# A change to a kernel

A Trainium2 kernel in Tile for eight cores. Each change is traced through the code before it is run; then its result is given, and at the end why.

## The inputs

From the reference program:

~~~python
kernel_name = 'mk_seq_preln_d1_jaxref_r4_9c2d89'
~~~

The reference program's inputs, by name, type and shape, before any split over the cores:

~~~text
L0_attn_x: bfloat16 [2, 2048, 256]
L0_attn_W_qkv_v: bfloat16 [64, 256]
L0_attn_W_qkv_u: bfloat16 [768, 64]
L0_attn_W_o_v: bfloat16 [64, 256]
L0_attn_W_o_u: bfloat16 [256, 64]
L0_ffn_gate_w: bfloat16 [8, 256]
L0_ffn_expert_bias: bfloat16 [8]
L0_ffn_w_up: bfloat16 [8, 352, 256]
L0_ffn_w_down: bfloat16 [8, 256, 352]
L0_ffn_shared_w_up: bfloat16 [352, 256]
L0_ffn_shared_w_down: bfloat16 [256, 352]
~~~

## The kernel

This version passes the check below.

~~~python
from concourse import mybir
import concourse.bass as bass
from concourse.masks import make_identity
from concourse.kernels.custom_comms.mesh import tile_mesh_allgather_device
BF = mybir.dt.bfloat16
F32 = mybir.dt.float32
ALU = mybir.AluOpType
AF = mybir.ActivationFunctionType
AX = mybir.AxisListType
C = 256
H = 16
E = 8
HID = 352
HP = 384
NS = 64
EPS = 1e-5
SHIFT = 65.0
LO, HI = 1e-30, 1e30
PF = None
GROUP = [list(range(8))]
def input_shard_spec():
    return {
        "L0_attn_x": ("core_a", ("core_b", "hbm"), None),
        "L0_ffn_w_up": (("core_a", "core_b", "hbm"), None, None),
        "L0_ffn_w_down": (("core_a", "core_b", "hbm"), None, None),
    }
def kernel(tc, ins, outs):
    nc = tc.nc
    x = ins["L0_attn_x"]
    of = outs[0][:, :, :].flatten_outer_dims()
    with (
        tc.sbuf_pool(name="const", bufs=1) as cp,
        tc.sbuf_pool(name="work", bufs=2) as wp,
        tc.sbuf_pool(name="pp", bufs=7) as pp,
        tc.psum_pool(name="sc", bufs=1) as scp,
        tc.psum_pool(name="yp", bufs=1) as ypp,
        tc.psum_pool(name="ms", bufs=2) as msp,
    ):
        nc.scalar.preload_act_table_set("natural_log_exp_and_others")
        xs = cp.tile([128, 4, C], BF, name="xs")
        wqv_n = cp.tile([64, C], BF, name="wqv_n")
        nc.sync.dma_start(out=wqv_n[:], in_=ins["L0_attn_W_qkv_v"][:, :])
        nc.sync.dma_start(out=xs[:], in_=x[0, :, :].rearrange("(t p) f -> p t f", p=128))
        wqu_n = cp.tile([128, 6, 2, 64], BF, name="wqu_n")
        for d in range(2):
            nc.sync.dma_start(
                out=wqu_n[:, :, d, :], in_=ins["L0_attn_W_qkv_u"].rearrange("(a p) r -> p a r", p=128))
        up_n = cp.tile([128, 2, 3, C], BF, name="up_n")
        dn_n = cp.tile([128, 2, 2, HP], BF, name="dn_n")
        for i, (u, d) in enumerate((
                (ins["L0_ffn_w_up"][0], ins["L0_ffn_w_down"][0]),
                (ins["L0_ffn_shared_w_up"], ins["L0_ffn_shared_w_down"]))):
            nc.sync.dma_start(out=up_n[:, i, 0:2, :], in_=u[0:256, :].rearrange("(a p) f -> p a f", p=128))
            nc.sync.dma_start(out=up_n[0:96, i, 2, :], in_=u[256:352, :])
            nc.sync.dma_start(out=dn_n[:, i, :, 0:HID], in_=d[:, :].rearrange("(a p) f -> p a f", p=128))
        wov_n = cp.tile([64, C], BF, name="wov_n")
        nc.sync.dma_start(out=wov_n[:], in_=ins["L0_attn_W_o_v"][:, :])
        wou_n = cp.tile([128, 2, 64], BF, name="wou_n")
        nc.sync.dma_start(out=wou_n[:], in_=ins["L0_attn_W_o_u"].rearrange("(a p) r -> p a r", p=128))
        gw_n = cp.tile([8, C], BF, name="gw_n")
        nc.sync.dma_start(out=gw_n[:], in_=ins["L0_ffn_gate_w"][:, :])
        eb = cp.tile([128, E], BF, name="eb")
        nc.sync.dma_start(out=eb[:], in_=ins["L0_ffn_expert_bias"][:].unsqueeze(0).broadcast_to([128, E]))
        ident = cp.tile([128, 128], BF, name="ident")
        make_identity(nc, ident[:])
        epsc = cp.tile([128, 1], F32, name="epsc")
        nc.vector.memset(epsc[:], EPS)
        negm = cp.tile([128, 128], BF, name="negm")
        nc.vector.memset(negm[:], -1.0 / C)
        wz = cp.tile([128, 512], BF, name="wz")
        nc.vector.memset(wz[:], 0.0)
        wqp = cp.tile([128, 4, 4, 32], BF, name="wqp")
        wkp = cp.tile([128, 4, 4, 32], BF, name="wkp")
        nc.vector.memset(wqp[:], 0.0)
        nc.vector.memset(wkp[:], 0.0)
        ind = cp.tile([128, 1], F32, name="ind")
        nc.vector.memset(ind[:], 0.0)
        for j in range(4):
            nc.vector.memset(ind[32 * j:32 * j + 1, :], 1.0)
        ksbd = cp.tile([128, 4, 4, NS], BF, name="ksbd")
        qbd = cp.tile([128, 4, 4, 4, 128], BF, name="qbd")
        nc.vector.memset(qbd[:, 0, :, :, :], 0.0)
        msel = cp.tile([128, 4, 4, 4, 32], BF, name="msel")
        nc.gpsimd.memset(msel[:, 0, :, :, :], 0.0)
        nc.gpsimd.memset(ksbd[:], 0.0)
        va = cp.tile([128, 16, H, 18], BF, name="va")
        nc.gpsimd.memset(va[:, :, :, 16:18], 1.0)
        nc.gpsimd.memset(up_n[96:128, :, 2, :], 0.0)
        nc.gpsimd.memset(dn_n[:, :, :, HID:HP], 0.0)
        def rf(i, n=1):
            return scp.tile([128, n * 512], F32, name=f"s{i}_{n}", offset=2048 * i)
        def rb(i):
            return scp.tile([128, 1024], BF, name=f"b{i}", offset=2048 * i)
        def ms_bf():
            return msp.tile([128, 1024], BF, name="msb", tag="ms")
        def ms_f():
            return msp.tile([128, 512], F32, name="msf", tag="ms")
        wqvT = cp.tile([128, 2, 64], BF, name="wqvT")
        wrow = cp.tile([128, 64], BF, name="wrow")
        wvT = cp.tile([128, C], BF, name="wvT")
        wovT = cp.tile([128, 2, 64], BF, name="wovT")
        wouT = cp.tile([64, C], BF, name="wouT")
        gwT = cp.tile([128, 2, E], BF, name="gwT")
        pw = ypp.tile([128, 512], F32, name="pw", tag="yp")
        def warm(n):
            for _ in range(n):
                nc.tensor.matmul(pw[:], negm[:], wz[:], start=True, stop=True)
        head = tc.manual_schedule(engines={mybir.EngineType.PE, mybir.EngineType.Activation, mybir.EngineType.DVE})
        head.__enter__()
        warm(4)
        stats = cp.tile([128, 4, 6], F32, name="stats")
        mv = cp.tile([128, 4, 2], F32, name="mv")
        lnv = cp.tile([128, 4], F32, name="lnv")
        rstd = cp.tile([128, 4], F32, name="rstd")
        hw = cp.tile([128, 4, 64], F32, name="hw")
        hl = cp.tile([128, 4, 2, 64], BF, name="hl")
        hT = cp.tile([128, 512], BF, name="hT")
        xT = cp.tile([128, 4, 2, 128], BF, name="xT")
        ps = rb(4)
        for k in range(2):
            nc.tensor.transpose(ps[:, k * 64:(k + 1) * 64], wqv_n[:, k * 128:(k + 1) * 128], ident[0:64, 0:64])
        nc.scalar.copy(wqvT[:].rearrange("p k r -> p (k r)"), ps[:, 0:128])
        for i in range(2):
            pst = rb(i)
            for t in (2 * i, 2 * i + 1):
                for k in range(2):
                    o = ((t - 2 * i) * 2 + k) * 128
                    nc.tensor.transpose(pst[:, o:o + 128], xs[:, t, k * 128:(k + 1) * 128], ident[:])
            if i == 0:
                ps = rf(3)
                for k in range(2):
                    nc.tensor.matmul(ps[:, 0:64], negm[:], wqvT[:, k, :], start=(k == 0), stop=(k == 1))
                nc.scalar.copy(wrow[:], ps[:, 0:64])
            nc.scalar.copy(xT[:, 2 * i:2 * i + 2, :, :].rearrange("p t k q -> p (t k q)"), pst[:, 0:512])
            for t in (2 * i, 2 * i + 1):
                nc.vector.bn_stats(stats[:, t, :], xs[:, t, :])
        for t in range(4):
            nc.vector.bn_aggr(mv[:, t, :], stats[:, t, :])
        nc.scalar.activation(lnv[:], mv[:, :, 1], AF.Ln, bias=epsc[:])
        nc.scalar.activation(rstd[:], lnv[:], AF.Exp, scale=-0.5)
        warm(1)
        ph = rf(3)
        for t in range(4):
            o = t * 64
            for k in range(2):
                nc.tensor.matmul(ph[:, o:o + 64], xT[:, t, k, :], wqvT[:, k, :], start=(k == 0), stop=False)
                nc.tensor.matmul(ph[:, o:o + 64], xT[:, t, k, :], wrow[:], start=False, stop=(k == 1))
        ps = rb(2)
        for a in range(6):
            nc.tensor.transpose(ps[:, a * 128:(a + 1) * 128], wqu_n[:, a, :, :].rearrange("p d r -> p (d r)"), ident[:])
        warm(2)
        nc.vector.tensor_tensor(hw[:], ph[:, 0:256].rearrange("p (t r) -> p t r", t=4),
                                rstd[:].unsqueeze(2).broadcast_to([128, 4, 64]), ALU.mult)
        nc.vector.tensor_copy(hl[:, :, 0, :], hw[:])
        nc.vector.tensor_tensor(hl[:, :, 1, :], hw[:], hl[:, :, 0, :], ALU.subtract)
        nc.vector.tensor_scalar(
            wqp[:, :, :, 1:17], ps[:, 0:256].rearrange("p (g j d) -> p g j d", g=4, j=4), 0.25, None, ALU.mult)
        nc.scalar.copy(wkp[:, :, :, 1:17], ps[:, 256:512].rearrange("p (g j d) -> p g j d", g=4, j=4))
        nc.scalar.copy(wvT[:], ps[:, 512:768])
        for i in range(2):
            pt2 = rb(i)
            for t in range(2):
                nc.tensor.transpose(pt2[:, t * 128:(t + 1) * 128], hl[:, 2 * i + t, :, :].rearrange("p a r -> p (a r)"), ident[:])
            (nc.scalar.copy if i else nc.vector.tensor_copy)(hT[:, i * 256:(i + 1) * 256], pt2[:, 0:256])
        warm(1)
        hall = cp.tile([128, 8, 512], BF, name="hall")
        tile_mesh_allgather_device(tc, hall[:], hT[:], "R p f -> S p R f", replica_groups=GROUP)
        for t in range(1, 4):
            nc.gpsimd.memset(qbd[:, t, :, :, :], 0.0)
            nc.gpsimd.memset(msel[:, t, :, :, :], 0.0)
        mneg = cp.tile([128, 4, H], F32, name="mneg")
        def q_raw(t, first=False):
            pq = [rf(4), rf(3)] if first else [ms_f()]
            n = 4 // len(pq)
            qc = wp.tile([128, 4, 128], BF, name="qc")
            for i, p in enumerate(pq):
                for g in range(n):
                    nc.tensor.matmul(p[:, g * 128:(g + 1) * 128], wqp[:, n * i + g, :, :], hT[:, t * 128:(t + 1) * 128], start=True, stop=True)
                (nc.scalar.copy if first and i == 0 else nc.vector.tensor_copy)(
                    qc[:, n * i:n * i + n, :], p[:, 0:n * 128].rearrange("p (g q) -> p g q", g=n))
            return qc
        def q_max(t, qc, hf):
            pss = ms_f()
            for g in (0, 1):
                nc.tensor.matmul(pss[:, g * 256:(g + 1) * 256], qc[:, 2 * hf + g, :], ksbd[:, 2 * hf + g, :, :], start=True, stop=True)
            nc.vector.tensor_reduce(mneg[:, t, 8 * hf:8 * hf + 8], pss[:, 0:512].rearrange("p (h s) -> p h s", h=8),
                                    axis=AX.X, op=ALU.max, negate=True)
            nc.vector.tensor_scalar(msel[:, t, 2 * hf:2 * hf + 2, :, 0], mneg[:, t, 8 * hf:8 * hf + 8].rearrange("p (g j) -> p g j", g=2),
                                    -SHIFT, None, ALU.add)
        def q_fin(t, g0, n, pq, cpy):
            one = bass.ds(t, 1)
            for g in range(g0, g0 + n):
                o = (g - g0) * 128
                nc.tensor.matmul(pq[:, o:o + 128], wqp[:, g, :, :], hT[:, bass.ds(t * 128, 128)], start=True, stop=False)
                nc.tensor.matmul(pq[:, o:o + 128], msel[:, one, g, :, :].rearrange("p o j d -> p (o j d)"), ident[:], start=False, stop=True)
            for j in range(4):
                cpy(qbd[32 * j:32 * j + 32, one, g0:g0 + n, j, :].rearrange("p o g q -> p (o g) q"),
                    pq[32 * j:32 * j + 32, 0:n * 128].rearrange("p (g q) -> p g q", g=n))
        def q_steps(t):
            s = {}
            return [lambda: s.update(qc=q_raw(t)), lambda: q_max(t, s["qc"], 0), lambda: q_max(t, s["qc"], 1), lambda: q_fin(t, 0, 4, ms_f(), nc.vector.tensor_copy)]
        kT = cp.tile([128, 4, 2048], BF, name="kT")
        hflat = hall[:].rearrange("p r f -> p (r f)")
        pe_pid = nc.tensor.partition_id()
        hoff = [None] + [nc.tensor.snap((pe_pid // 4) * 2048 + ((pe_pid + c) % 4) * 512) for c in range(1, 4)]
        def hsrc(c, o, n):
            if c == 0:
                return hT[:, o:o + n]
            return hflat[:, bass.ds(hoff[c] + o, n)]
        def k_step(c, g, eng, ps=None):
            ps = ps or ms_f()
            nc.tensor.matmul(ps[:, 0:512], wkp[:, g, :, :], hsrc(c, 0, 512), start=True, stop=True)
            o = kT[:, g, c * 512:(c + 1) * 512]
            if eng is nc.scalar:
                nc.scalar.activation(o, ps[:, 0:512], AF.Identity, bias=ind[:])
            else:
                nc.vector.tensor_scalar(o, ps[:, 0:512], ind[:], None, ALU.add)
        def v_step(c, hf):
            ps = ms_f()
            for i in range(2):
                nc.tensor.matmul(ps[:, i * 256:(i + 1) * 256], hsrc(c, (2 * hf + i) * 128, 128), wvT[:], start=True, stop=True)
            a = 4 * c + 2 * hf
            nc.vector.tensor_copy(va[:, a:a + 2, :, 0:16], ps[:, 0:512].rearrange("p (t h d) -> p t h d", t=2, h=H))
        wmine = cp.tile([128, 2, 768], BF, name="wmine")
        wshr = cp.tile([128, 2, 768], BF, name="wshr")
        wall = cp.tile([128, 8, 2 * 768], BF, name="wall")
        def wdst(i):
            return wmine if i == 0 else wshr
        def up_w(i, cpy=nc.vector.tensor_copy):
            ps = ms_bf()
            for k in range(2):
                for a in range(3):
                    o = k * HP + a * 128
                    nc.tensor.transpose(ps[:, o:o + 128], up_n[:, i, a, k * 128:(k + 1) * 128], ident[:])
            cpy(wdst(i)[:, 0, :], ps[:, 0:768])
        def dn_w(i, cpy=nc.vector.tensor_copy):
            ps = ms_bf()
            for a in range(3):
                for k in range(2):
                    o = a * C + k * 128
                    nc.tensor.transpose(ps[:, o:o + 128], dn_n[:, i, k, a * 128:(a + 1) * 128], ident[:])
            cpy(wdst(i)[:, 1, :], ps[:, 0:768])
        def w_gather():
            tile_mesh_allgather_device(tc, wall[:], wmine[:].rearrange("p a n -> p (a n)"), "R p f -> S p R f", replica_groups=GROUP)
        def w_up(e, k, a):
            src = wall[:, e, :] if e < 8 else wshr[:].rearrange("p a n -> p (a n)")
            o = k * HP + a * 128
            return src[:, o:o + 128]
        def w_dn(e, a):
            src = wall[:, e, :] if e < 8 else wshr[:].rearrange("p a n -> p (a n)")
            o = 768 + a * C
            return src[:, o:o + C]
        def small_w():
            ps = ms_bf()
            for k in range(2):
                nc.tensor.transpose(ps[:, k * 64:(k + 1) * 64], wov_n[:, k * 128:(k + 1) * 128], ident[0:64, 0:64])
                nc.tensor.transpose(ps[:, 128 + k * 8:128 + (k + 1) * 8], gw_n[:, k * 128:(k + 1) * 128], ident[0:8, 0:8])
                nc.tensor.transpose(ps[0:64, 256 + k * 128:256 + (k + 1) * 128], wou_n[:, k, :], ident[:])
            nc.vector.tensor_copy(wovT[:], ps[:, 0:128])
            nc.vector.tensor_copy(gwT[:], ps[:, 128:144])
            nc.vector.tensor_copy(wouT[:], ps[0:64, 256:512])
        qc0 = q_raw(0, True)
        for g in range(4):
            k_step(0, g, nc.vector if g % 2 else nc.scalar, rf(4 - g) if g == 2 else rf(1) if g == 3 else None)
        warm(2)
        pss = [rf(j) for j in (0, 3, 4, 2)]
        for g in range(4):
            for j in range(4):
                nc.tensor.matmul(pss[j][:, g * NS:(g + 1) * NS], qc0[32 * j:32 * j + 32, g, :], kT[32 * j:32 * j + 32, g, 0:NS],
                                 start=True, stop=True)
        for j in range(4):
            nc.vector.tensor_reduce(mneg[:, 0, j:16:4], pss[j][:, 0:4 * NS].rearrange("p (g s) -> p g s", g=4),
                                    axis=AX.X, op=ALU.max, negate=True)
        nc.vector.tensor_scalar(msel[:, 0, :, :, 0], mneg[:, 0, :].rearrange("p (g j) -> p g j", g=4), -SHIFT, None, ALU.add)
        up_w(0, nc.scalar.copy)
        warm(3)
        for g in range(4):
            q_fin(0, g, 1, (ms_f, ms_f, lambda: rf(3), lambda: rf(4))[g](), nc.scalar.copy if g % 2 else nc.vector.tensor_copy)
        for j in range(4):
            nc.gpsimd.tensor_copy(ksbd[32 * j:32 * j + 32, :, j, :], kT[32 * j:32 * j + 32, :, 0:NS])
        head.__exit__(None, None, None)
        mine3 = cp.tile([128, C], BF, name="mine3")
        early = cp.tile([128, 4, C], BF, name="early")
        every = cp.tile([128, 8, 3 * C], BF, name="every")
        last = [cp.tile([128, 8, C], BF, name=f"last{i}") for i in range(2)]
        okc = cp.tile([128, 4], F32, name="okc")
        st = {}
        def send_early():
            tile_mesh_allgather_device(tc, every[:], early[:, 0:3, :].rearrange("p t f -> p (t f)"), "R p f -> S p R f", replica_groups=GROUP)
            o = of.rearrange("(r t p) f -> t p r f", r=8, t=4)
            for t in range(3):
                nc.sync.dma_start(out=o[t], in_=every[:, :, t * C:(t + 1) * C])
        def send_last():
            with tc.collective(replica_groups=GROUP, shared_outs=[last[0][:], last[1][:]], sems=2) as cc:
                for i in range(2):
                    w = slice(64 * i, 64 * i + 64)
                    cc.remote_dma_broadcast_einops(last[i][w, :, :], mine3[w, :], remote_sem=cc.sems[i], repeat="R p f -> S p R f")
                for i in range(2):
                    cc.wait_inc(cc.sems[i], 16, acquire=[last[i][:]])
            o = of.rearrange("(r t p) f -> t p r f", r=8, t=4)[3]
            for i in range(2):
                w = slice(64 * i, 64 * i + 64)
                nc.sync.dma_start(out=o[w], in_=last[i][w, :, :])
        def vote():
            okb = wp.tile([128, 4], BF, name="okb")
            nc.vector.tensor_copy(okb[:], okc[:])
            ps = ms_f()
            nc.tensor.matmul(ps[:, 0:4], negm[:], okb[:], start=True, stop=True)
            worst = wp.tile([128, 1], F32, name="worst")
            nc.vector.tensor_reduce(worst[:], ps[:, 0:4], axis=AX.X, op=ALU.max)
            flag = wp.tile([128, 1], mybir.dt.int32, name="flag")
            nc.vector.tensor_scalar(flag[:], worst[:], -127.5 / C, None, ALU.is_gt)
            return nc.values_load(
                flag[0:1, 0:1],
                min_val=0, max_val=1, skip_runtime_bounds_check_because="written by a comparison, so 0 or 1")
        def again(z1):
            with tc.For_i(0, 4, 1) as t:
                one = bass.ds(t, 1)
                dm = wp.tile([128, H, 4], F32, name="dm")
                with tc.For_i(0, 4, 1) as c:
                    for h in range(H):
                        ps = ms_f()
                        nc.tensor.matmul(ps[:], qbd[:, one, h // 4, h % 4, :], kT[:, h // 4, bass.ds(c * 512, 512)], start=True, stop=True)
                        nc.vector.tensor_reduce(dm[:, h, bass.ds(c, 1)], ps[:], axis=AX.X, op=ALU.max)
                dx = wp.tile([128, H], F32, name="dx")
                nc.vector.tensor_reduce(dx[:], dm[:], axis=AX.X, op=ALU.max)
                mt = msel[:, one, :, :, 0].rearrange("p o g j -> p (o g) j")
                nc.vector.tensor_tensor(mt, mt, dx[:].rearrange("p (g j) -> p g j", g=4), ALU.subtract)
                q_fin(t, 0, 4, ms_f(), nc.vector.tensor_copy)
                yp = ypp.tile([128, H, 17], F32, name="yps", tag="yp")
                nc.tensor.matmul(yp[:].rearrange("p h d -> p (h d)"), negm[:], wz[:, 0:17 * H], start=True, stop=True, skip_group_check=True)
                with tc.For_i(0, 16, 1) as kt:
                    for g in range(4):
                        ps = rf(g)
                        nc.tensor.matmul(ps[:], kT[:, g, bass.ds(kt * 128, 128)], qbd[:, one, g, :, :], start=True, stop=True)
                        p = pp.tile([128, 2, 4, 128], BF, name="p")
                        nc.scalar.activation(p[:, 0, :, :].rearrange("p j q -> p (j q)"), ps[:], AF.Exp)
                        for j in range(4):
                            nc.tensor.matmul(yp[:, 4 * g + j, :], p[:, 0, j, :], va[:, bass.ds(kt, 1), 4 * g + j, 0:17],
                                             start=False, stop=False, skip_group_check=True)
                s, f = post_steps(t, redo={"z1": z1, "yp": yp})
                f["y_out"](False)
                for n in ("proj1", "proj2", "proj3", "tr2", "router"):
                    f[n]()
                f["up"](8)
                f["down"](8)
                with tc.For_i(0, 8, 1) as e:
                    we = wall[:, bass.ds(e, 1), :].rearrange("p o n -> p (o n)")
                    ps = ms_f()
                    for a in range(3):
                        for k in range(2):
                            o = k * HP + a * 128
                            nc.tensor.matmul(ps[:, a * 128:(a + 1) * 128], we[:, o:o + 128], s["xT2"][:, k, :], start=(k == 0), stop=(k == 1))
                    r = wp.tile([128, HP], BF, name="r", bufs=5)
                    h2 = wp.tile([128, HP], BF, name="h2", bufs=5)
                    nc.vector.tensor_scalar(r[:], ps[:, 0:HP], 0.0, None, ALU.max)
                    nc.vector.tensor_tensor(h2[:], r[:], r[:], ALU.mult)
                    ps = ms_f()
                    for a in range(3):
                        o = 768 + a * C
                        nc.tensor.matmul(ps[:, 0:C], h2[:, a * 128:(a + 1) * 128], we[:, o:o + C], start=(a == 0), stop=(a == 2))
                    nc.vector.scalar_tensor_tensor(s["acc"][:], ps[:, 0:C], s["g2"][:, bass.ds(e, 1)], s["acc"][:], ALU.mult, ALU.add)
                nc.vector.tensor_copy(early[:, one, :].rearrange("p o f -> p (o f)"), s["acc"][:])
        def post_steps(t, tail=False, redo=None):
            s = dict(redo or {})
            pf, pb = ms_f, ms_bf
            cpy = nc.scalar.copy if tail else nc.vector.tensor_copy
            def tmp(name, shape, dt):
                if name not in s:
                    s[name] = wp.tile(shape, dt, name=name)
                return s[name]
            def y_out(check=True):
                yp = s["yp"] if redo else st[t]
                rs = wp.tile([128, H], F32, name="rs")
                nc.vector.reciprocal(rs[:], yp[:, :, 16])
                yn = tmp("yn", [128, H, 16], BF)
                nc.vector.tensor_tensor(yn[:], yp[:, :, 0:16], rs[:].unsqueeze(2).broadcast_to([128, H, 16]), ALU.mult)
                if check:
                    ok = wp.tile([128, 2, H], F32, name="ok")
                    nc.vector.tensor_scalar(ok[:, 0, :], rs[:], LO, None, ALU.is_ge)
                    nc.vector.scalar_tensor_tensor(ok[:, 1, :], rs[:], HI, ok[:, 0, :], ALU.is_le, ALU.mult)
                    nc.vector.tensor_reduce(okc[:, t:t + 1], ok[:, 1, :], axis=AX.X, op=ALU.min)
            def proj1():
                ps = pb()
                yn = s["yn"][:].rearrange("p h d -> p (h d)")
                for k in range(2):
                    nc.tensor.transpose(ps[:, k * 128:(k + 1) * 128], yn[:, k * 128:(k + 1) * 128], ident[:])
                yT = tmp("yT", [128, 2, 128], BF)
                nc.vector.tensor_copy(yT[:], ps[:, 0:256].rearrange("p (k n) -> p k n", k=2))
            def proj2():
                ps = pf()
                for k in range(2):
                    nc.tensor.matmul(ps[0:64, 0:128], wovT[:, k, :], s["yT"][:, k, :], start=(k == 0), stop=(k == 1))
                z1 = tmp("z1", [64, 128], BF)
                nc.vector.tensor_copy(z1[:], ps[0:64, 0:128])
            def proj3():
                ps = pf()
                nc.tensor.matmul(ps[:, 0:C], s["z1"][:], wouT[:], start=True, stop=True)
                acc = wp.tile([128, C], F32, name="acc")
                nc.vector.tensor_tensor(acc[:], ps[:, 0:C], xs[:, bass.ds(t, 1), :].rearrange("p o f -> p (o f)"), ALU.add)
                s2 = wp.tile([128, 6], F32, name="s2")
                mv2 = wp.tile([128, 2], F32, name="mv2")
                nc.vector.bn_stats(s2[:], acc[:])
                nc.vector.bn_aggr(mv2[:], s2[:])
                l2 = wp.tile([128, 1], F32, name="l2")
                r2 = wp.tile([128, 1], F32, name="r2")
                nc.scalar.activation(l2[:], mv2[:, 1:2], AF.Ln, bias=epsc[:])
                nc.scalar.activation(r2[:], l2[:], AF.Exp, scale=-0.5)
                x2 = wp.tile([128, C], BF, name="x2")
                nc.vector.tensor_scalar(x2[:], acc[:], mv2[:, 0:1], r2[:], ALU.subtract, ALU.mult)
                s["acc"], s["x2"] = acc, x2
            def tr2():
                ps = pb()
                for k in range(2):
                    nc.tensor.transpose(ps[:, k * 128:(k + 1) * 128], s["x2"][:, k * 128:(k + 1) * 128], ident[:])
                xT2 = wp.tile([128, 2, 128], BF, name="xT2")
                nc.vector.tensor_copy(xT2[:], ps[:, 0:256].rearrange("p (k n) -> p k n", k=2))
                s["xT2"] = xT2
            def router():
                ps = ms_f()
                for k in range(2):
                    nc.tensor.matmul(ps[:, 0:E], s["xT2"][:, k, :], gwT[:, k, :], start=(k == 0), stop=(k == 1))
                lg = wp.tile([128, E], F32, name="lg")
                nc.vector.tensor_scalar(lg[:], ps[:, 0:E], -1.0, 80.0, ALU.mult, ALU.min)
                ex = wp.tile([128, E], F32, name="ex")
                nc.scalar.activation(ex[:], lg[:], AF.Exp)
                nc.vector.tensor_scalar(ex[:], ex[:], 1.0, None, ALU.add)
                sg = wp.tile([128, E], F32, name="sg")
                nc.vector.reciprocal(sg[:], ex[:])
                bi = wp.tile([128, E], F32, name="bi")
                nc.vector.tensor_tensor(bi[:], sg[:], eb[:], ALU.add)
                m8 = wp.tile([128, 8], F32, name="m8")
                nc.vector.max(m8[:], bi[:])
                g2 = wp.tile([128, E], F32, name="g2")
                nc.vector.scalar_tensor_tensor(g2[:], bi[:], m8[:, 1:2], sg[:], ALU.is_ge, ALU.mult)
                nc.vector.tensor_tensor(g2[:], g2[:], g2[:], ALU.mult)
                s["g2"] = g2
            def up(e):
                ps = rf(order.index(e) % 3) if tail else ms_f()
                for a in range(3):
                    for k in range(2):
                        nc.tensor.matmul(ps[:, a * 128:(a + 1) * 128], w_up(e, k, a), s["xT2"][:, k, :], start=(k == 0), stop=(k == 1))
                r = wp.tile([128, HP], BF, name="r", bufs=5)
                h2 = wp.tile([128, HP], BF, name="h2", bufs=5)
                if tail:
                    nc.scalar.activation(r[:], ps[:, 0:HP], AF.Relu)
                    if order.index(e) in (1, 4, 6):
                        nc.gpsimd.tensor_tensor(h2[:], r[:], r[:], ALU.mult)
                    elif order.index(e) in (2, 5, 7):
                        nc.scalar.activation(h2[:], r[:], AF.Square)
                    else:
                        nc.vector.tensor_tensor(h2[:], r[:], r[:], ALU.mult)
                else:
                    nc.vector.tensor_scalar(r[:], ps[:, 0:HP], 0.0, None, ALU.max)
                    nc.gpsimd.tensor_tensor(h2[:], r[:], r[:], ALU.mult)
                s["h", e] = h2
            def down(e):
                ps = rf(3 + order.index(e) % 2) if tail else ms_f()
                h2 = s["h", e]
                for a in range(3):
                    nc.tensor.matmul(ps[:, 0:C], h2[:, a * 128:(a + 1) * 128], w_dn(e, a), start=(a == 0), stop=(a == 2))
                acc = s["acc"]
                if e == 7:
                    nc.vector.scalar_tensor_tensor(mine3[:] if tail else early[:, bass.ds(t, 1), :].rearrange("p o f -> p (o f)"), ps[:, 0:C], s["g2"][:, e:e + 1], acc[:], ALU.mult, ALU.add)
                elif e == 8:
                    nc.vector.tensor_tensor(acc[:], ps[:, 0:C], acc[:], ALU.add)
                else:
                    nc.vector.scalar_tensor_tensor(acc[:], ps[:, 0:C], s["g2"][:, e:e + 1], acc[:], ALU.mult, ALU.add)
            order = [8, 0, 1, 2, 3, 4, 5, 6, 7]
            q = q_steps(t + 2) if redo is None and t < 2 else [None] * 4
            if redo:
                return s, {"y_out": y_out, "proj1": proj1, "proj2": proj2, "proj3": proj3, "tr2": tr2, "router": router, "up": up, "down": down}
            if tail:
                def keep(n):
                    def f():
                        pw = ypp.tile([128, 512], F32, name="pw2", tag="yp")
                        for _ in range(n):
                            nc.tensor.matmul(pw[:], ident[:], kT[:, 0, 0:512], start=True, stop=True)
                    return f
                def guard():
                    flag = vote()
                    with tc.If(flag > 0, preferred_fallthrough_block=PF):
                        again(s["z1"])
                    send_early()
                steps = [y_out, keep(3), proj1, proj2, guard, keep(1), proj3, keep(6), tr2]
                steps += [lambda e=e: up(e) for e in order[0:2]] + [router] + [lambda e=e: up(e) for e in order[2:4]]
                for i, e in enumerate(order):
                    steps.append(lambda e=e: down(e))
                    if i + 4 < 9:
                        steps.append(lambda e=order[i + 4]: up(e))
                steps.append(send_last)
                return steps
            steps = [y_out, proj1, q[0], proj2, q[1], proj3, q[2], None, q[3], None, tr2]
            steps += [lambda: up(order[0]), router]
            for i, e in enumerate(order):
                if i < 8:
                    steps.append(lambda e=order[i + 1]: up(e))
                steps.append(lambda e=e: down(e))
            return steps
        quads = [(t, kq, g, q) for t in range(4) for kq in range(4) for g in range(4) for q in range(4)]
        units, i = [], 0
        while i < len(quads):
            w = (2, 2, 1)[len(units) % 3]
            units.append(quads[i:i + w])
            i += w
        pt = {}
        def fill(u):
            ps = rf(2 * (u % 3), (2, 2, 1)[u % 3])
            n = len(units[u])
            for b, (t, kq, g, q) in enumerate(units[u]):
                kt = 4 * kq + q
                nc.tensor.matmul(ps[:, b * 512:(b + 1) * 512], kT[:, g, kt * 128:(kt + 1) * 128], qbd[:, t, g, :, :], start=True, stop=True)
            p = pp.tile([128, 2, 4, 128], BF, name="p")
            nc.scalar.activation(p[:, 0:n, :, :].rearrange("p k j q -> p (k j q)"), ps[:, 0:n * 512], AF.Exp)
            pt[u] = p
        def pv(u, b):
            t, kq, g, q = units[u][b]
            first = kq == 0 and g == 0 and q == 0
            if first:
                st[t] = ypp.tile([128, H, 17], F32, name="yps", tag="yp")
            for j in range(4):
                h = 4 * g + j
                nc.tensor.matmul(st[t][:, h, :], pt[u][:, b, j, :], va[:, 4 * kq + q, h, 0:17],
                                 start=(first and j == 0), stop=(kq == 3 and q == 3), skip_group_check=True)
        wst = [lambda: up_w(1), lambda: dn_w(1), small_w]
        q1 = q_steps(1)
        def kv_steps(c):
            return [lambda g=g: k_step(c, g, nc.vector) for g in range(4)] + [lambda hf=hf: v_step(c, hf) for hf in range(2)]
        pending = kv_steps(1) + q1[0:1] + kv_steps(2) + q1[1:2] + kv_steps(3) + q1[2:] + wst
        seq = {}
        for c in range(1, 4):
            seq[0, c] = len(pending) - (6, 13, 20)[c - 1]
        nu = len(units)
        LA = 3
        nq = 0
        def run(u):
            nonlocal pending, nq
            if u < nu:
                for (t, kq, g, q) in units[u]:
                    if g == 0 and q == 0:
                        while len(pending) > seq.get((t, kq), 10 ** 6):
                            pending.pop(0)()
                fill(u)
            if u < LA:
                return
            for b in range(len(units[u - LA])):
                t, kq, g, q = units[u - LA][b]
                pv(u - LA, b)
                nq += 1
                if kq == 3 and g == 3 and q == 3:
                    while pending:
                        f = pending.pop(0)
                        f and f()
                    pending = post_steps(t, tail=(t == 3))
                    pending.pop(0)()
                elif pending and nq % 2 == 0:
                    f = pending.pop(0)
                    f and f()
        with tc.manual_schedule(engines={mybir.EngineType.PE}):
            for u in range(nu + LA):
                run(u)
                if u < 2:
                    v_step(0, u)
                elif u == 2:
                    dn_w(0)
                    w_gather()
            while pending:
                pending.pop(0)()
~~~

## The check

Each version is built for the chip and then run in the instruction-level simulator with its race detector on. The run must end, and the outputs must be finite and agree with the reference within bounds. A version can fail by a data race, a semaphore race, a deadlock, NaN or inf, wrong values, a read of memory that it has not written, or a refusal by the build. The simulator fills memory that was never written with NaN and refuses most reads of bytes that still belong to an earlier tile. Tile gives a tile its slot at its first write; tiles of one tag take their slots in the order in which the code first writes them, while other ready work may be reordered; a deadlock over slots is found when the kernel is built. The race detector takes semaphore waits and drains, with what follows from them, as order. Queue order serves between TensorE's matmuls and transposes, except in the row-tile case below; on another engine it does not order a compute instruction's write after an earlier compute instruction's read, whatever the distance. It also counts as data races, when nothing orders them, two engines on one PSUM bank and 32-partition quadrant, reads included; two matmuls from different row tiles of one tiling mode into one bank and quadrant; and two Pool instructions in which different Q7 cores both read or both write the same 16 partitions, the cores being counted from each operand's start partition. A wait on an engine's compute instruction covers its earlier compute instructions. Most reads of SBUF or PSUM bytes last written under another tensor's name are refused, padding included.

## Change 1, to the kernel above

~~~diff
--- before.py
+++ after.py
@@ -14,9 +14,8 @@
 HP = 384
 NS = 64
 EPS = 1e-5
-SHIFT = 65.0
-LO, HI = 1e-30, 1e30
-PF = None
+SHIFT = 70.0
+LO, HI = 1e-34, 1e32
 GROUP = [list(range(8))]
 def input_shard_spec():
     return {
@@ -310,6 +309,8 @@
             nc.vector.tensor_reduce(worst[:], ps[:, 0:4], axis=AX.X, op=ALU.max)
             flag = wp.tile([128, 1], mybir.dt.int32, name="flag")
             nc.vector.tensor_scalar(flag[:], worst[:], -127.5 / C, None, ALU.is_gt)
+            return flag
+        def load_vote(flag):
             return nc.values_load(
                 flag[0:1, 0:1],
                 min_val=0, max_val=1, skip_runtime_bounds_check_because="written by a comparison, so 0 or 1")
@@ -478,11 +479,11 @@
                             nc.tensor.matmul(pw[:], ident[:], kT[:, 0, 0:512], start=True, stop=True)
                     return f
                 def guard():
-                    flag = vote()
-                    with tc.If(flag > 0, preferred_fallthrough_block=PF):
+                    flag = load_vote(s["flag"])
+                    with tc.If(flag > 0):
                         again(s["z1"])
                     send_early()
-                steps = [y_out, keep(3), proj1, proj2, guard, keep(1), proj3, keep(6), tr2]
+                steps = [y_out, keep(3), proj1, lambda: s.update(flag=vote()), proj2, guard, keep(1), proj3, keep(6), tr2]
                 steps += [lambda e=e: up(e) for e in order[0:2]] + [router] + [lambda e=e: up(e) for e in order[2:4]]
                 for i, e in enumerate(order):
                     steps.append(lambda e=e: down(e))
~~~

### Trace

1. The diff, in order.
   - Hunk 1: `SHIFT` goes from 65 to 70, `LO, HI` become `1e-34, 1e32`, and `PF` is removed. `SHIFT` feeds `msel` in `q_max` and in the head. `LO` and `HI` feed `ok` in `y_out`.
   - Hunk 2: `vote()` returns the tile `flag` (wp, [128,1] int32), and `load_vote(flag)` takes over the `values_load`.
   - Hunk 3: `guard` loads `s["flag"]`, and the `tc.If` drops its keyword.
   - Also in hunk 3: a step `lambda: s.update(flag=vote())` stands between `proj1` and `proj2`. It touches PSUM tag `ms` (2 slots) and the wp tags `okb`, `worst`, `flag`.

2. Does any line still name `PF`? The only printed use was `preferred_fallthrough_block=PF` in `guard`, and hunk 3 deletes it. Its value was `None`. The default of the argument is not printed, but it only concerns block layout, so both branches of the `If` keep their meaning.

3. What does the shift do to the exponent? `mneg` is the negated maximum over the 64 sampled keys, and `msel` is `mneg - 70` in bf16. `q_fin` adds it through `ident` into row 32j of the query block, and `kT` holds 1.0 there through `ind`. Each `ACTIVATE` therefore computes exp(s - m - 70), with one constant per query and head. Rounding `msel` to bf16 moves that constant by at most about 0.25 to 0.5 for magnitudes of 64 to 256. It cancels in `yp * rs`, because numerator and denominator carry the same factor.

4. Can the denominator become too small? The sampled keys, `kT[..., 0:NS]`, are among the 2048 keys summed, so the sum is at least about e^-70 = 4e-31, or 2.4e-31 with a rounding of 0.5. Its reciprocal is then at most about 4e30, below the new `HI` of 1e32. Under the old `HI` of 1e30 that query would have failed the test, so the bounds moved along with the shift. The smallest fp32 and bf16 normal is 1.2e-38, about e^-87. A key is lost only when it is 17 below the maximum, a weight of about 4e-8, which is far below bf16 error.

5. Can it become too large? fp32 exp overflows at an argument of 88.7, which is now s - m = 158.7 instead of 153.7, so overflow to inf is further off than before. The new `LO` accepts sums up to 1e34. The products with `va` and their sum stay well under 3.4e38 unless values of `va` exceed 1e4. bf16 `p` has the fp32 exponent range. `rs` at 1e-34 is a normal number, so the multiplication by `rs` loses nothing. The immediates 1e-34 and 1e32 are fp32 normals, and the Trainium skill states that an instruction immediate is fp32.

6. Does the repair path depend on 65? `again` computes `dx` from `qbd` and `kT`, whose product already includes the current shift, and subtracts `dx` from `msel`. The new maximum is about 0 whatever the shift was. The router's 80.0 has no link to it.

7. Are all inputs of the earlier vote written? It reads `okc[:]`, four columns. `y_out` writes `okc[:, t:t + 1]` for t = 0, 1, 2 in the earlier `post_steps`. For t = 3 the first step in the tail list is `y_out`, popped at once after `post_steps(3, tail=True)`. The order is then `keep(3)`, `proj1`, vote. All four writes precede in program order, and Tile records the RAW dependency from those DVE writes to `okb`.

8. Does `s["flag"]` exist when it is read? In the tail `redo` is None, so `s = {}`. The list is popped in order: the lambda stores `flag`, `proj2` stores `z1`, then `guard` reads both. `load_vote` is defined at the same level as `vote`, and its parameter is the tile. Inside `guard`, the local `flag` is the register value used in `flag > 0`.

9. PSUM slots in tag `ms`. Call the slot taken by `proj1` X. Then `proj1` has X, vote Y and `proj2` X, with `guard` taking none before the `If`. PE order is manual: `proj1` transposes, vote matmul, `proj2` matmuls. X is freed by the `yT` copy on DVE, Y by the `worst` reduction. The vote matmul needs only `okb`, whose producer chain is `okc`, `ok`, `rs`, `yp`, and none of these waits on `proj2`. The `yT` copy needs only `proj1`. Could DVE be ordered so that PE waits for it and it for PE? A later DVE op such as the `z1` copy depends on the `proj2` matmul, which comes after `yT` and the slot release, so no cycle forms. After the `If`, the remainder of the tail in this tag, `proj3`, `tr2` and `router`, rotates through the same two slots, each evacuated by its own DVE op.

10. Bank conflicts. The vote matmul and the `worst` reduction share one bank, but the RAW edge between them carries a semaphore. The other `ms` slot is a separate bank, and `keep` writes the `yp` bank. `keep(3)` takes that slot only after the `yp` reads of `y_out` release `st[3]`.

11. Life of `flag` across `proj2`. Is its slot reused before `values_load`? Tag `flag` is first written once in the kernel, since `again` never calls `vote`, and release waits for every accessor, the load included. `flag[0:1, 0:1]` was written by the DVE comparison over all 128 partitions. The register loads run after it through the RAW dependency Tile tracks, even with `proj2` in between.

12. Does `proj2` moving between the vote and the load alter `z1` in the `If`? `proj2` already preceded `guard`. Inside `again`, `tmp("z1")` finds the passed tile and rewrites it. The last trip, t = 3, leaves the right value for the tail's `proj3`. `early` for t = 0 to 2 is replaced before `send_early`, as `guard` still places it after the `If`.

13. Vote arithmetic: all good gives -128/256 = -0.5, not above -0.498. One bad partition gives -127/256 = -0.496, which is. The bf16 ones and zeros are exact.

14. Forecast. No certain fault is found. The riskiest new access is the separated read of `flag` in `load_vote(s["flag"])`. It is closed by `s.update(flag=vote())` standing two places earlier and by Tile's dependency on the DVE write. The numerical change is closed by e^70 = 2.5e30 lying below `HI`. The version is expected to pass.

Verdict before the run: it passes the check (chance of passing: 90 in 100).

### Result

The version passed the check.

## Why change 1 passed

A near version produced NaN or inf:

~~~text
concourse.bass_interp.WorkerFailure: Worker process crashed during simulation: 1 (exit code 1), 2 (exit code 1), 3 (exit code 1), 4 (exit code 1), 5 (exit code 1), 6 (exit code 1), 7 (exit code 1), 8 (exit code 1)
Worker 1 raised bass_rust.NonfiniteError: rs_968 has 32768 nonfinite elements, 100%
(The other workers' errors are in this exception's `raised`, and on stderr.)
~~~

From that version to this one:

~~~diff
--- before.py
+++ after.py
@@ -15,7 +15,6 @@
 NS = 64
 EPS = 1e-5
-SHIFT = 400.0
-LO, HI = 1e-30, 1e30
-PF = None
+SHIFT = 70.0
+LO, HI = 1e-34, 1e32
 GROUP = [list(range(8))]
 def input_shard_spec():
@@ -311,4 +310,6 @@
             flag = wp.tile([128, 1], mybir.dt.int32, name="flag")
             nc.vector.tensor_scalar(flag[:], worst[:], -127.5 / C, None, ALU.is_gt)
+            return flag
+        def load_vote(flag):
             return nc.values_load(
                 flag[0:1, 0:1],
@@ -479,9 +480,9 @@
                     return f
                 def guard():
-                    flag = vote()
-                    with tc.If(flag > 0, preferred_fallthrough_block=PF):
+                    flag = load_vote(s["flag"])
+                    with tc.If(flag > 0):
                         again(s["z1"])
                     send_early()
-                steps = [y_out, keep(3), proj1, proj2, guard, keep(1), proj3, keep(6), tr2]
+                steps = [y_out, keep(3), proj1, lambda: s.update(flag=vote()), proj2, guard, keep(1), proj3, keep(6), tr2]
                 steps += [lambda e=e: up(e) for e in order[0:2]] + [router] + [lambda e=e: up(e) for e in order[2:4]]
                 for i, e in enumerate(order):
~~~

The riskiest edit is the constant, because it sets how small the softmax denominator can get. `SHIFT` enters through `-SHIFT, None, ALU.add` into `msel`. The `AF.Exp` in `fill` then evaluates exp(s - m - SHIFT), with m the maximum over the first 64 keys. Those 64 keys are among the 2048 summed.

With `SHIFT = 70.0` the denominator is at least about e^-70 = 4e-31, or 2.4e-31 after a bf16 rounding of 0.5. Its reciprocal is then at most about 4e30, finite and below the new `HI` of 1e32. `LO = 1e-34` accepts sums up to 1e34. The shift cancels in `yp * rs`.

The near version had `SHIFT = 400.0`. e^-400 is about 1e-174, far below fp32, so every exponential not some 300 above the sampled maximum becomes 0. `nc.vector.reciprocal(rs[:], yp[:, :, 16])` then gives inf. The message names `rs_968` with 32768 nonfinite elements, 100%. 128 x 16 x 16 is the size of the broadcast of `rs`, so likely it was refused where `yn` reads it. The vote acts only later, so it cannot rescue that value. The rule comes from fp32 range in the code's arithmetic and from the message.

On a chip. No chip run of this version is shown, and a pass in the simulator leaves that open.

The trace in hindsight. Steps 3 and 4 decided it: they carry the shift to the denominator and bound the reciprocal by about 4e30, and the near version's `rs` shows the quantity that fails when the shift is too large. Step 2 rested on the unprinted default of `preferred_fallthrough_block`; the pass shows that the build accepts its omission. Steps 7 to 11, on the earlier vote and its later load, rested on Tile's dependency tracking and PSUM slot order; the pass settles those for the checker. Nothing printed shows that the `If` was taken, so the repair path of steps 6 and 12 still rests on the reading of the code.

To carry over. When a softmax shift constant changes, bound the denominator from both sides in fp32, check its reciprocal stays finite, and compare that range with the acceptance bounds changed alongside it.
